# A change to a kernel

A Trainium2 kernel in raw Bass. Each change is traced through the code before it is run; then its result is given, and at the end why.

## The inputs

From the reference program:

~~~python
kernel_name = 'mk_adaln_d1_jaxref_r8_479349'
_drawn_inputs = setup_inputs
def setup_inputs(seed: int=0):
    np.random.seed(seed)
    _w = jnp.asarray
    def _L0_attn_setup():
        import jax, jax.numpy as jnp
        import numpy as np
        B, S, H = (4, 256, 256)
        key = jax.random.key(seed)
        k1, k2, k3 = jax.random.split(key, 3)
        xav_qkv = float(np.sqrt(6.0 / (H + 3 * H)))
        xav_out = float(np.sqrt(6.0 / (H + H)))
        return {'hidden_states': jax.random.normal(k1, (B, S, H), dtype=jnp.float32), 'w_qkv': jax.random.uniform(k2, (3 * H, H), minval=-xav_qkv, maxval=xav_qkv, dtype=jnp.float32), 'b_qkv': jnp.zeros((3 * H,), dtype=jnp.float32), 'w_out': jax.random.uniform(k3, (H, H), minval=-xav_out, maxval=xav_out, dtype=jnp.float32), 'b_out': jnp.zeros((H,), dtype=jnp.float32)}
    _L0_attn_in = _L0_attn_setup()
    def _L0_ffn_setup():
        import jax, jax.numpy as jnp
        import numpy as np
        GROUP_SIZE = 64
        def ternary_quant(w_fp32, g=GROUP_SIZE):
            w = w_fp32.astype(jnp.bfloat16)
            w_g = w.reshape(-1, g)
            scale = jnp.clip(jnp.mean(jnp.abs(w_g), axis=-1, keepdims=True), 1e-08, None)
            q = jnp.clip(jnp.round(w_g / scale), -1, 1)
            w_hat = (q * scale).reshape(w.shape)
            return w + jax.lax.stop_gradient(w_hat - w)
        def rms_norm(x):
            eps = jnp.finfo(x.dtype).eps.astype(jnp.float32)
            xf = x.astype(jnp.float32)
            inv = jax.lax.rsqrt(jnp.mean(xf * xf, axis=-1, keepdims=True) + eps)
            return (xf * inv).astype(x.dtype)
        key = jax.random.key(seed)
        k1, k2, k3 = jax.random.split(key, 3)
        B, S, D = (2, 256, 256)
        H = 4 * D
        x = jax.random.normal(k1, (B, S, D), dtype=jnp.float32).astype(jnp.bfloat16)
        w_gate_up = jax.random.normal(k2, (2 * H, D), dtype=jnp.float32) * 0.02
        w_proj = jax.random.normal(k3, (D, H), dtype=jnp.float32) * 0.02
        return {'x': x, 'w_gate_up': w_gate_up, 'w_proj': w_proj}
    _L0_ffn_in = _L0_ffn_setup()
    _L0_c = _w((lambda *s: np.random.randn(*s).astype(np.float32) * 0.05)(2, 256))
    _L0_wmod = _w((lambda *s: np.random.randn(*s).astype(np.float32) * 0.05)(256, 6 * 256) * 256 ** (-0.5))
    _d = {'L0_attn_hidden_states': _L0_attn_in['hidden_states'], 'L0_attn_w_qkv': _L0_attn_in['w_qkv'], 'L0_attn_b_qkv': _L0_attn_in['b_qkv'], 'L0_attn_w_out': _L0_attn_in['w_out'], 'L0_attn_b_out': _L0_attn_in['b_out'], 'L0_ffn_w_gate_up': _L0_ffn_in['w_gate_up'], 'L0_ffn_w_proj': _L0_ffn_in['w_proj'], 'L0_c': _L0_c, 'L0_wmod': _L0_wmod}
    _x0 = _d['L0_attn_hidden_states']
    _d['L0_attn_hidden_states'] = jax.random.normal(jax.random.fold_in(jax.random.key(seed), 1), (2, 512, 256), dtype=_x0.dtype)
    del _x0
    return _d
def setup_inputs(seed=0):
    import zlib
    import numpy as np
    out = dict(_drawn_inputs(seed))
    spreads = {'L0_attn_b_qkv': (0.0, 0.333), 'L0_attn_b_out': (0.0, 0.338)}
    factors = {}
    for name, (base, spread) in spreads.items():
        noise = np.random.default_rng([zlib.crc32(name.encode()), seed]).standard_normal(out[name].shape)
        drawn = base * np.exp(spread * noise) if base else spread * noise
        out[name] = jnp.asarray(drawn.astype(out[name].dtype))
    for name, factor in factors.items():
        out[name] = (out[name] * factor).astype(out[name].dtype)
    return out
~~~

## The kernel

This version passes the check below. Parts that the changes do not touch are left out, as marked.

~~~python
import concourse.bass as bass
from concourse import mybir
from contextlib import ExitStack
F32 = mybir.dt.float32
F32R = mybir.dt.float32r
BF16 = mybir.dt.bfloat16
FP16 = mybir.dt.float16
ALU = mybir.AluOpType
ACT = mybir.ActivationFunctionType
AX = mybir.AxisListType
P = 128
B, S, D = 2, 512, 256
HID = 4 * D
TB = S // P
NT = B * TB
DC = D // P
HT = HID // P
GROUP = 64
CH = 1024
NG = CH // GROUP
GU_CHUNKS = 2 * HID * D // (P * CH)
PR_CHUNKS = D * HID // (P * CH)
NCH = GU_CHUNKS + PR_CHUNKS
CT = HT // PR_CHUNKS
STAGE = 4
WARM = 5
SCALE = 1.0 / 16.0
LN_EPS = 1e-5
RMS_EPS = 2.0 ** -23
MIN_SCALE = 1.0011717677116394e-08
MAGIC = 1.5 * 2.0 ** 23
SPLIT = 1.0 + 2.0 ** -9
SA, CA, GA, SB, CB, GB = range(6)
RATIO_STEPS = 6
QORDER = [0, 2, 1, 3, 4, 5]
BLOCKS = [(0, 0), (1, 0), (0, 1), (1, 1)]
HIDDEN = [(c, b, t) for c, b in BLOCKS for t in range(CT)]
W_T_AFTER = [2, 3, 4, 6]
W_T_AFTER_HIDDEN = [4, 13]
MS0_AFTER = 9
_ORDER = [
    ("cols", 6), ("A", 0), ("vecs", 1), ("modA", 6), ("woT", 7), ("zT", 0, 0, 4), ("zT", 0, 1, 5),
    ("modG", 6), ("T", 0, 0, 2), ("T", 0, 1, 3), ("M", 0), ("cbo", 6), ("gaB", 4), ("V", 0, 6), ("V", 1, 7),
    ("S", 0, 0), ("S", 1, 1), ("V", 2, 6), ("V", 3, 7), ("zT", 1, 0, 4), ("zT", 1, 1, 5),
    ("T", 1, 0, 2), ("T", 1, 1, 3), ("gcbB", 4), ("V", 4, 6), ("V", 5, 7), ("V", 6, 6), ("V", 7, 7),
]
for _n in range(NT):
    _ORDER.append(("PT", _n, 2 + _n % 2))
    if _n + 2 < NT:
        _ORDER.append(("S", _n + 2, _n % 2))
    _ORDER.append(("PV", _n, 6 + _n % 2))
    if _n == 1:
        _ORDER += [("modB", 4), ("gbB", 5)]
    if _n == 5:
        _ORDER += [("z2T", 0, 0, 4), ("z2T", 0, 1, 5)]
    if _n in W_T_AFTER:
        _ORDER.append(("wT", QORDER[W_T_AFTER.index(_n)], 4 + _n % 2))
for _u in range(len(HIDDEN)):
    _ORDER += [("gate", _u, _u % 2), ("up", _u, 2 + _u % 2)]
    if _u == 2:
        _ORDER += [("z2T", 1, 0, 4), ("z2T", 1, 1, 5)]
    if _u in W_T_AFTER_HIDDEN:
        _ORDER.append(("wT", QORDER[len(W_T_AFTER) + W_T_AFTER_HIDDEN.index(_u)], 4 + _u % 2))
    if _u == MS0_AFTER:
        _ORDER.append(("ms", 0, 4))
for _n in range(NT):
    _ORDER.append(("Y", _n, 6 + _n % 2))
    if _n == 1:
        _ORDER.append(("ms", 1, 5))
USES, BEFORE, _last = {}, {}, {}
for _u in _ORDER:
    _bank, _use = _u[-1], _u[:-1]
    USES[_use] = (_bank, sum(1 for _b, _ in USES.values() if _b == _bank))
    if _bank in _last:
        BEFORE[_use] = _last[_bank]
    _last[_bank] = _use
def build(nc, x_d, wqkv_d, bqkv_d, wout_d, bout_d, wgu_d, wpr_d, c_d, wmod_d, out_d):
    ctx = ExitStack()
    with ctx:
        attention = ExitStack()
        def sb(name, shape, dt=F32, scope=ctx):
            return scope.enter_context(nc.sbuf_tensor(name, shape, dt))
        def sem(name):
            return ctx.enter_context(nc.semaphore(name))
# ... lines 85 to 88 left out
        ones = sb("ones", [P, P])
        rows = sb("rows", [6, D])
        cols = sb("cols_sb", [P, 2, DC, 6])
        ec = sb("ec", [P, 2, B])
# ... lines 93 to 95 left out
        modc = sb("modc", [P, 6, DC, B])
        gabs = sb("gabs", [P, DC, B])
        gsgn = sb("gsgn", [P, DC, B])
        cbo = sb("cbo", [P, DC])
        gcb = sb("gcb", [P, DC, B])
        diag = sb("diag", [P, 4, P])
        diag2 = sb("diag2", [P, 4, P])
        gaB = sb("gaB_sb", [P, B, D])
        gcbB = sb("gcbB_sb", [P, B, D])
        gbB = sb("gbB_sb", [P, B, D])
# ... lines 106 to 126 left out
        wq = sb("wq", [P, NCH, CH], BF16)
        gsum = sb("gsum", [P, NCH, NG])
        gscale = sb("gscale", [P, NCH, NG], BF16)
        ginv = sb("ginv", [P, NCH, NG])
        quant = sb("quant", [P, 2, CH], FP16)
# ... lines 132 to 141 left out
        A = sb("A_sb", [P, DC, D], scope=attention)
        M = sb("M_sb", [P, DC, D + 2], scope=attention)
        hT = sb("hT", [P, DC, B, S], scope=attention)
        TT = sb("TT", [P, DC, B, S], scope=attention)
        V = sb("V_sb", [P, NT, D], scope=attention)
# ... lines 147 to 156 left out
        bank = [ctx.enter_context(nc.psum_tensor(f"bank{k}", [P, 512], F32)) for k in range(8)]
        bank_written = [sem(f"bank_written{k}") for k in range(8)]
        d_rows = sem("d_rows")
        d_x = [sem(f"d_x{k}") for k in range(2 * B)]
        d_wqk, d_wv, d_wout = sem("d_wqk"), sem("d_wv"), sem("d_wout")
        d_modA, d_modG, d_modB = sem("d_modA"), sem("d_modG"), sem("d_modB")
# ... lines 163 to 175 left out
        s_cbo = sem("s_cbo")
# ... lines 177 to 179 left out
        s_modB = sem("s_modB")
        s_A = sem("s_A")
# ... lines 182 to 185 left out
        s_B = sem("s_B")
# ... lines 187 to 200 left out
        s_ratio = sem("s_ratio")
# ... lines 202 to 212 left out
        s_out = sem("s_out")
        def written(eng, *use):
            k, n = USES[use]
            eng.wait_ge(bank_written[k], n + 1)
            return bank[k]
        def reader_done(name, *at):
            if name in ("S", "PT", "PV", "V", "gate", "up", "Y", "ms"):
                return {"S": s_prob, "PT": s_probT, "PV": s_res, "V": s_V, "gate": s_sg, "up": s_g,
                        "Y": s_y, "ms": s_msq}[name], at[0] + 1
            if name in ("zT", "T", "z2T"):
                return {"zT": s_hT, "T": s_T, "z2T": s_h2}[name], DC * at[0] + at[1] + 1
            if name == "wT":
                return s_wT, QORDER.index(at[0]) + 1
            return {"cols": (s_cols, 1), "modA": (s_mod, 1), "modG": (s_mod, 2), "modB": (s_mod, 3), "A": (s_A, 1),
                    "woT": (s_woT, 1), "vecs": (s_vecs, 1), "M": (s_M, 1), "cbo": (s_cbo, 1),
                    "gaB": (s_B, 1), "gcbB": (s_B, 2), "gbB": (s_B, 3)}[name]
        def added(u):
            return sum(1 for c, b, t in HIDDEN[:u + 1] if c * CT + t)
        block = ctx.enter_context(nc.Block())
        @block.sync
        def _(sp):
            x_v = x_d.rearrange("b (p i) d -> b p (i d)", p=P)
            wmod_v = wmod_d.rearrange("(p k) n -> p k n", p=P)
            wqkv_v = wqkv_d.rearrange("(m p j) d -> p m (j d)", m=3, p=P)
            wqkv_s = wqkv[:, :, :, :].rearrange("p m j d -> p m (j d)")
            def load_x(b):
                for half in range(2):
                    i = TB // 2 * half
                    sp.dma_start(x[:, b * TB + i:b * TB + i + 2, :].rearrange("p i d -> p (i d)"),
                                 x_v[b, :, i * D:(i + 2) * D]).then_inc(d_x[2 * b + half], 16)
            sp.dma_start(wqkv_s[:, 0:2, :], wqkv_v[:, 0:2, :]).then_inc(d_wqk, 16)
            load_x(0)
            sp.dma_start(wmod[:, :, 0:2 * D], wmod_v[:, :, 0:2 * D]).then_inc(d_modA, 16)
            sp.dma_start(wout[:, :, :], wout_d.rearrange("(o p) d -> p o d", p=P)).then_inc(d_wout, 16)
            sp.dma_start(wmod[:, :, 2 * D:3 * D], wmod_v[:, :, 2 * D:3 * D]).then_inc(d_modG, 16)
            sp.dma_start(wqkv_s[:, 2, :], wqkv_v[:, 2, :]).then_inc(d_wv, 16)
            load_x(1)
            gu_v = wgu_d.rearrange("(c p t) d -> c p (t d)", p=P, t=CT)
            pr_v = wpr_d.rearrange("(o p) h -> o p h", p=P)
            for k, c in enumerate(QORDER):
                if k == 2:
                    sp.dma_start(wmod[:, :, 3 * D:6 * D], wmod_v[:, :, 3 * D:6 * D]).then_inc(d_modB, 16)
                if k >= STAGE:
                    sp.wait_ge(s_cast, k - STAGE + 1)
                src = gu_v[c] if c < GU_CHUNKS else pr_v[c - GU_CHUNKS]
                sp.dma_start(raw[:, k % STAGE, :], src).then_inc(d_w[k], 16)
            out_v = out_d.rearrange("b (p i) d -> b p (i d)", p=P)
            for n in range(0, NT, 2):
                sp.wait_ge(s_out, n + 2)
                b, i = n // TB, n % TB
                sp.dma_start(out_v[b, :, i * D:(i + 2) * D],
                             x[:, n:n + 2, :].rearrange("p i d -> p (i d)")).then_inc(d_out, 16)
            sp.wait_ge(d_out, 16 * NT // 2)
        @block.gpsimd
        def _(pool):
# ... lines 268 to 273 left out
            pool.wait_ge(s_pool, 2)
            pool.tensor_scalar(identb[:, :], ident[:, :], 1.0, None, ALU.mult).then_inc(s_const, 1)
            chain = [2]
            def link(ins):
                chain[0] += 1
                ins.then_inc(s_pool, 1)
                pool.wait_ge(s_pool, chain[0])
            pool.wait_ge(s_const, 3)
            def rstd_of(b):
                t = slice(b * TB, b * TB + TB)
                pool.wait_ge(s_mv, b + 1)
                link(pool.tensor_scalar(ve[:, t], mv[:, t, 1], LN_EPS, None, ALU.add))
                pool.tensor_tensor(rstd[:, t], ve[:, t], nhalf[:, t], ALU.pow).then_inc(s_rstd, 1)
            def add_bias(n):
                pool.wait_ge(s_B, 2)
                pool.wait_ge(s_z, n + 1)
                pool.tensor_tensor(x[:, n, :], x[:, n, :], gcbB[:, n // TB, :], ALU.add).then_inc(s_xb, 1)
            def rstd2_of(n):
                pool.wait_ge(s_mv2, n + 1)
                link(pool.tensor_scalar(ve2[:, n:n + 1], mv2[:, n, 1:2], LN_EPS, None, ALU.add))
                pool.tensor_tensor(rstd2[:, n:n + 1], ve2[:, n:n + 1], nhalf[:, n:n + 1],
                                   ALU.pow).then_inc(s_rstd2, 1)
            def rms_of(b):
                t = slice(b * TB, b * TB + TB)
                pool.wait_ge(s_msq, b + 1)
                pool.tensor_tensor(rms[:, t], msq[:, t], nhalf[:, t], ALU.pow).then_inc(s_rms, 1)
            def straight_through(k, step):
                w, t = wq[:, QORDER[k], :], what[:, k % 2, :]
                if step == 0:
                    pool.wait_ge(s_what, k + 1)
                    pool.tensor_tensor(t, t, w, ALU.subtract).then_inc(s_tern, 1)
                else:
                    pool.wait_ge(s_tern, 2 * k + 1)
                    pool.tensor_tensor(w, w, t, ALU.add).then_inc(s_tern, 1)
            rstd_of(0)
            rstd_of(1)
            add_bias(0)
            straight_through(0, 0)
            straight_through(0, 1)
            add_bias(1)
            straight_through(1, 0)
            straight_through(1, 1)
            for n in range(NT):
                if n + 2 < NT:
                    add_bias(n + 2)
                rstd2_of(n)
                k = 2 + n // 2
                if n < 6 and n % 2:
                    straight_through(k, 0)
                    straight_through(k, 1)
            for u, (c, b, t) in enumerate(HIDDEN):
                if u in (5, 9):
                    straight_through(5, u // 9)
                if c * CT + t == 0:
                    continue
                pool.wait_ge(s_sq, u + 1)
                ins = pool.tensor_tensor(acc[:, b, :], acc[:, b, :], sq[:, u % 2, :], ALU.add)
                ins.then_inc(s_acc, 1)
                pool.wait_ge(s_acc, added(u))
                if u == MS0_AFTER + 1:
                    rms_of(0)
            rms_of(1)
        @block.scalar
        def _(act):
            act.dma_start(rows[0:2, :], c_d).then_inc(d_rows, 16)
            act.dma_start(rows[2:5, :], bqkv_d.rearrange("(r d) -> r d", r=3)).then_inc(d_rows, 16)
            act.dma_start(rows[5:6, :], bout_d.rearrange("(r d) -> r d", r=1)).then_inc(d_rows, 16)
            act.wait_ge(s_cols, 1)
            act.activation(ec[:, :, :], cols[:, 0, :, 0:2], ACT.Exp, scale=-1.0).then_inc(s_ec, 1)
            def h_chunk(b, dc):
                ps = written(act, "zT", b, dc)
                if b == 0 and dc == 0:
                    act.wait_ge(s_modA, 1)
                ins = act.activation(hT[:, dc, b, :], ps[:, :], ACT.Identity, bias=modc[:, SA, dc, b:b + 1],
                                     scale=modc[:, CA, dc, b:b + 1])
                ins.then_inc(s_hT, 1)
            def t_chunk(b, dc):
                ps = written(act, "T", b, dc)
                if b == 0 and dc == 0:
                    act.wait_ge(s_vecs, 1)
                ins = act.activation(TT[:, dc, b, :], ps[:, :], ACT.Identity, bias=uk[:, dc:dc + 1])
                ins.then_inc(s_T, 1)
            def spread(name, dst):
                ps = written(act, name)
                ins = act.activation(dst[:, :, :].rearrange("p b d -> p (b d)"), ps[:, :], ACT.Copy)
                ins.then_inc(s_B, 1)
            def exponentials(n):
                ps = written(act, "S", n)
                act.wait_ge(s_nb, n + 1)
                if n >= 2:
                    written(act, "PT", n - 2)
                ins = act.activation(prob[:, n % 2, :], ps[:, :], ACT.Exp, bias=nbias[:, n:n + 1],
                                     scale=SCALE, accum_out=rsum[:, n:n + 1])
                ins.then_inc(s_prob, 1)
            def prob_t(n):
                ps = written(act, "PT", n)
                if n >= 2:
                    written(act, "PV", n - 2)
                ins = act.activation(probT[:, n % 2, :, :].rearrange("p k q -> p (k q)"), ps[:, :], ACT.Copy)
                ins.then_inc(s_probT, 1)
            def cast(k):
                act.wait_ge(d_w[k], 16)
                act.activation(wq[:, QORDER[k], :], raw[:, k % STAGE, :], ACT.Copy).then_inc(s_cast, 1)
            def h2_chunk(b, dc):
                ps = written(act, "z2T", b, dc)
                if b == 0 and dc == 0:
                    act.wait_ge(s_modB, 1)
                if b == 1:
                    act.wait_ge(s_lo, dc + 1)
                ins = act.activation(h2[:, dc, :], ps[:, :], ACT.Identity, bias=modc[:, SB, dc, b:b + 1],
                                     scale=modc[:, CB, dc, b:b + 1])
                ins.then_inc(s_h2, 1)
                act.wait_ge(s_h2, DC * b + dc + 1)
                act.activation(h2hi[:, dc, b, :], h2[:, dc, :], ACT.Copy).then_inc(s_hi, 1)
            def w_t(c):
                ps = written(act, "wT", c)[:, :].bitcast(BF16)
                if c < GU_CHUNKS:
                    dst = wguT[:, c, :, :, :].rearrange("p d t h -> p (d t h)")
                    ins = act.activation(dst, ps, ACT.Copy)
                else:
                    oc = c - GU_CHUNKS
                    ins = act.activation(wprT[:, :, oc * P:(oc + 1) * P],
                                         ps.rearrange("p (h o) -> p h o", h=HT), ACT.Copy)
                ins.then_inc(s_wT, 1)
            ps = written(act, "woT")
            act.activation(woT[:, :, :].rearrange("p j o -> p (j o)"), ps[:, :], ACT.Copy).then_inc(s_woT, 1)
            h_chunk(0, 0)
            h_chunk(0, 1)
            t_chunk(0, 0)
            t_chunk(0, 1)
            ps = written(act, "M")
            act.activation(M[:, :, 0:D], ps[:, :].rearrange("p (c o) -> p c o", c=DC), ACT.Copy).then_inc(s_M, 1)
            spread("gaB", gaB)
            cast(0)
            cast(1)
            h_chunk(1, 0)
            h_chunk(1, 1)
            exponentials(0)
            t_chunk(1, 0)
            t_chunk(1, 1)
            spread("gcbB", gcbB)
            exponentials(1)
            cast(2)
            for n in range(NT):
                prob_t(n)
                if n + 2 < NT:
                    exponentials(n + 2)
                if n < NCH - 3:
                    cast(n + 3)
                if n == 2:
                    spread("gbB", gbB)
                if n - 1 in W_T_AFTER:
                    w_t(QORDER[W_T_AFTER.index(n - 1)])
                if n == 6:
                    h2_chunk(0, 0)
                    h2_chunk(0, 1)
            def silu(u):
                ps = written(act, "gate", u)
                if u >= 2:
                    act.wait_ge(s_g, u - 1)
                ins = act.activation(sg[:, u % 2, :], ps[:, :], ACT.Silu)
                ins.then_inc(s_sg, 1)
            def halves(u):
                c, b, t = HIDDEN[u]
                act.wait_ge(s_g, u + 1)
                act.activation(ghi[:, b, c * CT + t, :], g32[:, u % 2, :], ACT.Copy).then_inc(s_ghi, 1)
                if c * CT + t == 0:
                    dst = acc[:, b, :]
                else:
                    dst = sq[:, u % 2, :]
                    if u >= 3:
                        act.wait_ge(s_acc, added(u - 2))
                act.activation(dst, g32[:, u % 2, :], ACT.Square).then_inc(s_sq, 1)
            silu(0)
            for u in range(1, len(HIDDEN) + 1):
                if u - 2 in W_T_AFTER_HIDDEN:
                    w_t(QORDER[len(W_T_AFTER) + W_T_AFTER_HIDDEN.index(u - 2)])
                if u < len(HIDDEN):
                    silu(u)
# ... lines 453 to 457 left out
        def _(dve):
            chain = [0]
            def link(ins):
                chain[0] += 1
                ins.then_inc(s_dve, 1)
                dve.wait_ge(s_dve, chain[0])
            def stats_of(b):
                for i in range(TB):
                    n = b * TB + i
                    if i % 2 == 0:
                        dve.wait_ge(d_x[2 * b + i // 2], 16)
                    last = dve.bn_stats(stats[:, n, :], x[:, n, :])
                link(last)
                for n in range(b * TB, b * TB + TB):
                    last = dve.bn_aggr(mv[:, n, :], stats[:, n, :])
                last.then_inc(s_mv, 1)
            def normalise(b):
                dve.wait_ge(s_rstd, b + 1)
                for n in range(b * TB, b * TB + TB):
                    dve.tensor_scalar(z[:, n, :], x[:, n, :], mv[:, n, 0:1], rstd[:, n:n + 1],
                                      ALU.subtract, ALU.mult).then_inc(s_z, 1)
            def gate(j):
                link(dve.scalar_tensor_tensor(gabs[:, :, :], modc[:, j, :, :], -1.0, modc[:, j, :, :],
                                              ALU.mult, ALU.max))
                link(dve.tensor_scalar(gabs[:, :, :], gabs[:, :, :], 0.25, None, ALU.max))
                link(dve.tensor_scalar(gsgn[:, :, :], modc[:, j, :, :], 0.0, 2.0, ALU.is_ge, ALU.mult))
                link(dve.scalar_tensor_tensor(modc[:, j, :, :], gsgn[:, :, :], -1.0, gabs[:, :, :],
                                              ALU.add, ALU.mult))
            def diagonals(dst, src):
                for b in range(B):
                    for oc in range(DC):
                        last = dve.tensor_scalar(dst[:, b * DC + oc, :], ident[:, :], src[:, oc, b:b + 1],
                                                 None, ALU.mult)
                last.then_inc(s_diag, 1)
            def values(n):
                ps = written(dve, "V", n)
                if n == 0:
                    dve.wait_ge(s_B, 1)
                dve.tensor_scalar(cqs[:, n:n + 1], ps[:, D:D + 1], bqbk[:, 0:1], SCALE, ALU.add, ALU.mult)
                ins = dve.tensor_tensor(V[:, n, :], ps[:, 0:D], gaB[:, n // TB, :], ALU.mult)
                ins.then_inc(s_V, 1)
            def maximum(n):
                ps = written(dve, "S", n)
                link(dve.reduce_max(rowmax[:, n:n + 1], ps[:, :], AX.X))
                link(dve.tensor_scalar(smax[:, n:n + 1], rowmax[:, n:n + 1], SCALE, cqs[:, n:n + 1],
                                       ALU.mult, ALU.add))
                dve.tensor_scalar(nbias[:, n:n + 1], smax[:, n:n + 1], -1.0, cqs[:, n:n + 1],
                                  ALU.mult, ALU.add).then_inc(s_nb, 1)
            def residual(n):
                dve.wait_ge(s_prob, n + 1)
                link(dve.reciprocal(rinv[:, n:n + 1], rsum[:, n:n + 1]))
                ps = written(dve, "PV", n)
                dve.wait_ge(s_xb, n + 1)
                ins = dve.scalar_tensor_tensor(x[:, n, :], ps[:, 0:D], rinv[:, n:n + 1], x[:, n, :],
                                               ALU.mult, ALU.add)
                ins.then_inc(s_res, 1)
                dve.wait_ge(s_res, n + 1)
                link(dve.bn_stats(stats2[:, n, :], x[:, n, :]))
                dve.bn_aggr(mv2[:, n, :], stats2[:, n, :]).then_inc(s_mv2, 1)
            def normalise2(n):
                dve.wait_ge(s_rstd2, n + 1)
                dve.tensor_scalar(z[:, n, :], x[:, n, :], mv2[:, n, 0:1], rstd2[:, n:n + 1],
                                  ALU.subtract, ALU.mult).then_inc(s_z2, 1)
            def each_of(v, c):
                return v[:, c, :].unsqueeze(2).to_broadcast([P, NG, GROUP])
            def groups(v):
                return v.rearrange("p (g n) -> p g n", n=GROUP)
            def ratio(k):
                c = QORDER[k]
                w = wq[:, c, :]
                done_steps = RATIO_STEPS * k
                dve.wait_ge(s_cast, k + 1)
                dve.tensor_reduce(gsum[:, c, :], groups(w), AX.X, ALU.add, apply_absolute_value=True)\
                   .then_inc(s_ratio, 1)
                dve.wait_ge(s_ratio, done_steps + 1)
                dve.tensor_scalar(gscale[:, c, :], gsum[:, c, :], 1.0 / GROUP, MIN_SCALE, ALU.mult, ALU.max)\
                   .then_inc(s_ratio, 1)
                dve.wait_ge(s_ratio, done_steps + 2)
                dve.reciprocal(ginv[:, c, :], gscale[:, c, :]).then_inc(s_ratio, 1)
                dve.wait_ge(s_ratio, done_steps + 3)
                if k >= 2:
                    dve.wait_ge(s_what, k - 1)
                dve.scalar_tensor_tensor(groups(quant[:, k % 2, :]), groups(w), 1.0 / SPLIT, each_of(ginv, c),
                                         ALU.mult, ALU.mult).then_inc(s_ratio, 1)
                q = quant[:, k % 2, :]
                dve.wait_ge(s_ratio, done_steps + 4)
                dve.tensor_scalar(q, q, MAGIC, MAGIC, ALU.add, ALU.subtract).then_inc(s_ratio, 1)
                dve.wait_ge(s_ratio, done_steps + 5)
                dve.tensor_scalar(q, q, 1.0, -1.0, ALU.min, ALU.max).then_inc(s_ratio, 1)
            def scaled(k):
                dve.wait_ge(s_ratio, RATIO_STEPS * (k + 1))
                if k >= 2:
                    dve.wait_ge(s_tern, 2 * (k - 1))
                dve.tensor_tensor(groups(what[:, k % 2, :]), groups(quant[:, k % 2, :]),
                                  each_of(gscale, QORDER[k]), ALU.mult).then_inc(s_what, 1)
            def modulation(part, first, last, ready=None):
                ps = written(dve, ("modA", "modG", "modB")[part])
                ins = dve.tensor_copy(modc[:, first:last, :, :].rearrange("p j c b -> p (j c b)"),
                                      ps[:, 0:(last - first) * DC * B])
                ins.then_inc(s_mod, 1)
                dve.wait_ge(s_mod, part + 1)
                if ready is not None:
                    slot = first + 1
                    dve.tensor_scalar(modc[:, slot, :, :], modc[:, slot, :, :], 1.0, None, ALU.add)\
                       .then_inc(ready, 1)
            def lower(b):
                for dc in range(DC):
                    dve.wait_ge(s_hi, DC * b + dc + 1)
                    dve.tensor_tensor(h2lo[:, dc, b, :], h2[:, dc, :], h2hi[:, dc, b, :].bitcast(F32),
                                      ALU.subtract).then_inc(s_lo, 1)
            ps = written(dve, "cols")
            ins = dve.tensor_copy(cols[:, :, :, :].rearrange("p a k r -> p (a k r)"), ps[:, 0:24])
            ins.then_inc(s_cols, 1)
            dve.wait_ge(s_ec, 1)
            link(dve.tensor_scalar(e1[:, :, :], ec[:, :, :], 1.0, None, ALU.add))
            link(dve.reciprocal(rc[:, :, :], e1[:, :, :]))
            dve.tensor_tensor(sc[:, :, :], cols[:, 0, :, 0:2], rc[:, :, :], ALU.mult).then_inc(s_sc, 1)
            dve.tensor_copy(bqr[:, :, :], cols[:, 0, :, 2:3].to_broadcast([P, 2, P])).then_inc(s_bqr, 1)
            ps = written(dve, "A")
            dve.tensor_copy(A[:, :, :].rearrange("p c e -> p (c e)"), ps[:, :]).then_inc(s_A, 1)
            stats_of(0)
            ps = written(dve, "vecs")
            dve.tensor_copy(uk[:, :], ps[:, 0:2])
            dve.tensor_copy(M[:, :, D:D + 1].rearrange("p c o -> p (c o)"), ps[:, 2:4])
            dve.tensor_copy(bqbk[:, :], ps[:, 4:5]).then_inc(s_vecs, 1)
            modulation(0, SA, CA + 1, s_modA)
            normalise(0)
            modulation(1, GA, GA + 1)
            gate(GA)
            diagonals(diag, modc[:, GA, :, :])
            stats_of(1)
            normalise(1)
            ps = written(dve, "cbo")
            dve.tensor_tensor(cbo[:, :], ps[:, 0:DC], cols[:, 1, :, 5], ALU.add).then_inc(s_cbo, 1)
            dve.wait_ge(s_cbo, 1)
            for oc in range(DC):
                last = dve.tensor_scalar(gcb[:, oc, :], modc[:, GA, oc, :], cbo[:, oc:oc + 1], None, ALU.mult)
            link(last)
            diagonals(diag2, gcb[:, :, :])
            values(0)
            values(1)
            maximum(0)
            maximum(1)
            values(2)
            values(3)
            ratio(0)
            scaled(0)
            for n in range(TB, NT):
                values(n)
                if n == TB:
                    ratio(1)
            for n in range(NT):
                if n + 2 < NT:
                    maximum(n + 2)
                if n == 0:
                    scaled(1)
                if n == 1:
                    modulation(2, SB, GB + 1, s_modB)
                    gate(GB)
                    dve.wait_ge(s_B, 1)
                    diagonals(diag, modc[:, GB, :, :])
                residual(n)
                if n >= 1:
                    normalise2(n - 1)
                k = 2 + n // 2
                if k < NCH and n % 2 == 0:
                    ratio(k)
                elif k < NCH:
                    scaled(k)
                if n == 6:
                    lower(0)
            normalise2(NT - 1)
            def product(u):
                ps = written(dve, "up", u)
                dve.wait_ge(s_sg, u + 1)
                if u >= 2:
                    dve.wait_ge(s_ghi, u - 1)
                    dve.wait_ge(s_sq, u - 1)
                    dve.wait_ge(s_glo, u - 1)
                ins = dve.tensor_tensor(g32[:, u % 2, :], ps[:, :], sg[:, u % 2, :], ALU.mult)
                ins.then_inc(s_g, 1)
            def rest(u):
                c, b, t = HIDDEN[u]
                dve.wait_ge(s_ghi, u + 1)
                dve.tensor_tensor(glo[:, b, c * CT + t, :], g32[:, u % 2, :],
                                  ghi[:, b, c * CT + t, :].bitcast(F32), ALU.subtract).then_inc(s_glo, 1)
            def mean_squares(b):
                ps = written(dve, "ms", b)
                dve.tensor_scalar(msq[:, b * TB:b * TB + TB], ps[:, 0:TB], 1.0 / HID, RMS_EPS,
                                  ALU.mult, ALU.add).then_inc(s_msq, 1)
            product(0)
            for u in range(1, len(HIDDEN) + 1):
# ... lines 650 to 656 left out
            for n in range(NT):
                b = n // TB
                ps = written(dve, "Y", n)
                if n % TB == 0:
                    dve.wait_ge(s_rms, b + 1)
                dve.scalar_tensor_tensor(y[:, n % 2, :], ps[:, 0:D], rms[:, n:n + 1], gbB[:, b, :],
                                         ALU.mult, ALU.mult).then_inc(s_y, 1)
                if n == 1:
                    mean_squares(1)
                dve.wait_ge(s_y, n + 1)
                dve.tensor_tensor(x[:, n, :], x[:, n, :], y[:, n % 2, :], ALU.add).then_inc(s_out, 1)
        @block.tensor
        def _(pe):
            def take(*use):
                k, n = USES[use]
                if n:
                    pe.wait_ge(*reader_done(*BEFORE[use]))
                return bank[k]
            def done(ins, *use):
                ins.then_inc(bank_written[USES[use][0]], 1)
            def z_t(name, b, dc, ready):
                ps = take(name, b, dc)
                for i in range(TB):
                    pe.wait_ge(ready, b * TB + i + 1)
                    ins = pe.transpose(ps[:, i * P:(i + 1) * P], z[:, b * TB + i, dc * P:(dc + 1) * P],
                                       ident[:, :])
                done(ins, name, b, dc)
            def modulation(name, first, last):
                ps = take(name)
                for s in range((last - first) * DC):
                    col = first * D + s * P
                    for k in range(2):
                        ins = pe.matmul(ps[:, s * B:s * B + B], wmod[:, k, col:col + P], sc[:, k, :],
                                        start=(k == 0), stop=(k == 1))
                done(ins, name)
            def q_keys(b, ec_):
                ps = take("T", b, ec_)
                for dc in range(DC):
                    pe.wait_ge(s_hT, DC * b + dc + 1)
                    ins = pe.matmul(ps[:, :], A[:, dc, ec_ * P:(ec_ + 1) * P], hT[:, dc, b, :],
                                    start=(dc == 0), stop=(dc == DC - 1))
                done(ins, "T", b, ec_)
            def values(n):
                b, i = n // TB, n % TB
                ps = take("V", n)
                for dc in range(DC):
                    ins = pe.matmul(ps[:, 0:D + 1], hT[:, dc, b, i * P:(i + 1) * P], M[:, dc, 0:D + 1],
                                    start=(dc == 0), stop=(dc == DC - 1))
                done(ins, "V", n)
            def spread(name, src, k):
                ps = take(name)
                pe.wait_ge(s_diag, k)
                ins = pe.matmul(ps[:, :], ones[:, :], src[:, :, :].rearrange("p s q -> p (s q)"),
                                start=True, stop=True)
                done(ins, name)
            def scores(n):
                b, i = n // TB, n % TB
                ps = take("S", n)
                pe.wait_ge(s_T, DC * (b + 1))
                for dc in range(DC):
                    ins = pe.matmul(ps[:, :], TT[:, dc, b, i * P:(i + 1) * P], hT[:, dc, b, :],
                                    start=(dc == 0), stop=(dc == DC - 1))
                done(ins, "S", n)
            def prob_t(n):
                ps = take("PT", n)
                pe.wait_ge(s_prob, n + 1)
                for k in range(TB):
                    ins = pe.transpose(ps[:, k * P:(k + 1) * P], prob[:, n % 2, k * P:(k + 1) * P], ident[:, :])
                done(ins, "PT", n)
            def context(n):
                b = n // TB
                ps = take("PV", n)
                pe.wait_ge(s_probT, n + 1)
                pe.wait_ge(s_V, TB * (b + 1))
                for k in range(TB):
                    ins = pe.matmul(ps[:, 0:D], probT[:, n % 2, k, :], V[:, b * TB + k, :],
                                    start=(k == 0), stop=(k == TB - 1))
                done(ins, "PV", n)
            def w_t(c):
                ps = take("wT", c)[:, :].bitcast(BF16)
                pe.wait_ge(s_tern, 2 * (QORDER.index(c) + 1))
                for j in range(CH // P):
                    if c < GU_CHUNKS:
                        dc, t = j // CT, j % CT
                        src = wq[:, c, t * D + dc * P:t * D + (dc + 1) * P]
                    else:
                        half, t = j // CT, j % CT
                        src = wq[:, c, half * P * CT + t:(half + 1) * P * CT:CT]
                    ins = pe.transpose(ps[:, j * P:(j + 1) * P], src, identb[:, :])
                done(ins, "wT", c)
# ... lines 747 to 749 left out
            pe.wait_ge(s_const, 3)
            pe.wait_ge(d_rows, 48)
            ps = take("cols")
            for a in range(2):
# ... lines 754 to 787 left out
            pe.wait_ge(d_modG, 16)
            modulation("modG", GA, GA + 1)
            pe.wait_ge(s_A, 1)
            pe.wait_ge(s_hT, DC)
            q_keys(0, 0)
# ... lines 793 to 800 left out
            done(ins, "M")
            ps = take("cbo")
            for oc in range(DC):
                for j in range(2):
                    ins = pe.matmul(ps[:, oc:oc + 1], woT[:, j, oc * P:(oc + 1) * P], cols[:, 0, j, 4:5],
                                    start=(j == 0), stop=(j == 1))
            done(ins, "cbo")
            spread("gaB", diag, 1)
            pe.wait_ge(s_M, 1)
            pe.wait_ge(s_vecs, 1)
            values(0)
            values(1)
            scores(0)
            scores(1)
            values(2)
            values(3)
            z_t("zT", 1, 0, s_z)
            z_t("zT", 1, 1, s_z)
            q_keys(1, 0)
            q_keys(1, 1)
            spread("gcbB", diag2, 2)
            for n in range(TB, NT):
                values(n)
            for n in range(NT):
                prob_t(n)
                if n + 2 < NT:
                    scores(n + 2)
                context(n)
                if n == 1:
                    pe.wait_ge(d_modB, 16)
                    modulation("modB", SB, GB + 1)
                    spread("gbB", diag, 3)
                if n == 5:
                    z_t("z2T", 0, 0, s_z2)
                    z_t("z2T", 0, 1, s_z2)
                if n in W_T_AFTER:
                    w_t(QORDER[W_T_AFTER.index(n)])
            def hidden(name, u, c, b, t):
                ps = take(name, u)
                for dc in range(DC):
                    for h, half in enumerate((h2hi, h2lo)):
                        ins = pe.matmul(ps[:, :], wguT[:, c, dc, t, :], half[:, dc, b, :],
                                        start=(dc == 0 and h == 0), stop=(dc == DC - 1 and h == 1))
                done(ins, name, u)
            last_of = [max(u for u, h in enumerate(HIDDEN) if h[1] == b) for b in range(B)]
            def squares(b):
                ps = take("ms", b)
                pe.wait_ge(s_acc, added(last_of[b]))
                for i in range(TB):
                    ins = pe.matmul(ps[:, i:i + 1], acc[:, b, i * P:(i + 1) * P], ones[:, 0:1],
                                    start=True, stop=True)
                done(ins, "ms", b)
            for u, (c, b, t) in enumerate(HIDDEN):
                if t == 0:
                    if b == 0:
                        pe.wait_ge(s_wT, 2 * c + 2)
                    if c == 0:
                        pe.wait_ge(s_lo, DC * (b + 1))
                hidden("gate", u, c, b, t)
                hidden("up", u, c + PR_CHUNKS, b, t)
                if u == 2:
                    z_t("z2T", 1, 0, s_z2)
                    z_t("z2T", 1, 1, s_z2)
                if u in W_T_AFTER_HIDDEN:
                    w_t(QORDER[len(W_T_AFTER) + W_T_AFTER_HIDDEN.index(u)])
                if u == MS0_AFTER:
                    squares(0)
            pe.wait_ge(s_wT, NCH)
            for n in range(NT):
                b, i = n // TB, n % TB
# ... lines 871 to 880 left out
_INS = ["L0_attn_hidden_states", "L0_attn_w_qkv", "L0_attn_b_qkv", "L0_attn_w_out", "L0_attn_b_out",
        "L0_ffn_w_gate_up", "L0_ffn_w_proj", "L0_c", "L0_wmod"]
_OUT = ((B, S, D), "float32")
def kernel(**inputs):
# ... lines 885 to 890 left out
    for name in _INS:
        a = _np.ascontiguousarray(inputs[name])
        arrays[f"in_{name}"] = a
        args.append(nc.dram_tensor(f"in_{name}", a.shape, _mybir.dt.from_np(a.dtype), kind="ExternalInput").ap())
    out = nc.dram_tensor("out", _OUT[0], _mybir.dt.from_np(_np.dtype(_OUT[1])), kind="ExternalOutput").ap()
# ... lines 896 to 899 left out
~~~

## The check

Each version is built for the chip and then run in the instruction-level simulator with its race detector on. The run must end, and the outputs must be finite and agree with the reference within bounds. A version can fail by a data race, a semaphore race, a deadlock, NaN or inf, wrong values, a read of memory that it has not written, or a refusal by the build. The simulator fills memory that was never written with NaN and refuses most reads of bytes that still belong to an earlier tile. The race detector takes semaphore waits and drains, with what follows from them, as order. Queue order serves between TensorE's matmuls and transposes, except in the row-tile case below; on another engine it does not order a compute instruction's write after an earlier compute instruction's read, whatever the distance. It also counts as data races, when nothing orders them, two engines on one PSUM bank and 32-partition quadrant, reads included; two matmuls from different row tiles of one tiling mode into one bank and quadrant; and two Pool instructions in which different Q7 cores both read or both write the same 16 partitions, the cores being counted from each operand's start partition. A wait on an engine's compute instruction covers its earlier compute instructions. Most reads of SBUF or PSUM bytes last written under another tensor's name are refused, padding included.

## Change 1, to the kernel above

~~~diff
--- before.py
+++ after.py
@@ -23,7 +23,7 @@
 NCH = GU_CHUNKS + PR_CHUNKS
 CT = HT // PR_CHUNKS
 STAGE = 4
-WARM = 5
+WARM = 7
 SCALE = 1.0 / 16.0
 LN_EPS = 1e-5
 RMS_EPS = 2.0 ** -23
@@ -43,6 +43,7 @@
     ("modG", 6), ("T", 0, 0, 2), ("T", 0, 1, 3), ("M", 0), ("cbo", 6), ("gaB", 4), ("V", 0, 6), ("V", 1, 7),
     ("S", 0, 0), ("S", 1, 1), ("V", 2, 6), ("V", 3, 7), ("zT", 1, 0, 4), ("zT", 1, 1, 5),
     ("T", 1, 0, 2), ("T", 1, 1, 3), ("gcbB", 4), ("V", 4, 6), ("V", 5, 7), ("V", 6, 6), ("V", 7, 7),
+    ("modB", 5),
 ]
 for _n in range(NT):
     _ORDER.append(("PT", _n, 2 + _n % 2))
@@ -50,7 +51,7 @@
         _ORDER.append(("S", _n + 2, _n % 2))
     _ORDER.append(("PV", _n, 6 + _n % 2))
     if _n == 1:
-        _ORDER += [("modB", 4), ("gbB", 5)]
+        _ORDER.append(("gbB", 5))
     if _n == 5:
         _ORDER += [("z2T", 0, 0, 4), ("z2T", 0, 1, 5)]
     if _n in W_T_AFTER:
@@ -240,6 +241,9 @@
                     i = TB // 2 * half
                     sp.dma_start(x[:, b * TB + i:b * TB + i + 2, :].rearrange("p i d -> p (i d)"),
                                  x_v[b, :, i * D:(i + 2) * D]).then_inc(d_x[2 * b + half], 16)
+            sp.dma_start(rows[0:2, :], c_d).then_inc(d_rows, 16)
+            sp.dma_start(rows[2:5, :], bqkv_d.rearrange("(r d) -> r d", r=3)).then_inc(d_rows, 16)
+            sp.dma_start(rows[5:6, :], bout_d.rearrange("(r d) -> r d", r=1)).then_inc(d_rows, 16)
             sp.dma_start(wqkv_s[:, 0:2, :], wqkv_v[:, 0:2, :]).then_inc(d_wqk, 16)
             load_x(0)
             sp.dma_start(wmod[:, :, 0:2 * D], wmod_v[:, :, 0:2 * D]).then_inc(d_modA, 16)
@@ -317,10 +321,9 @@
                 if n + 2 < NT:
                     add_bias(n + 2)
                 rstd2_of(n)
-                k = 2 + n // 2
-                if n < 6 and n % 2:
-                    straight_through(k, 0)
-                    straight_through(k, 1)
+                if n in (0, 2, 4):
+                    straight_through(2 + n // 2, 0)
+                    straight_through(2 + n // 2, 1)
             for u, (c, b, t) in enumerate(HIDDEN):
                 if u in (5, 9):
                     straight_through(5, u // 9)
@@ -335,9 +338,6 @@
             rms_of(1)
         @block.scalar
         def _(act):
-            act.dma_start(rows[0:2, :], c_d).then_inc(d_rows, 16)
-            act.dma_start(rows[2:5, :], bqkv_d.rearrange("(r d) -> r d", r=3)).then_inc(d_rows, 16)
-            act.dma_start(rows[5:6, :], bout_d.rearrange("(r d) -> r d", r=1)).then_inc(d_rows, 16)
             act.wait_ge(s_cols, 1)
             act.activation(ec[:, :, :], cols[:, 0, :, 0:2], ACT.Exp, scale=-1.0).then_inc(s_ec, 1)
             def h_chunk(b, dc):
@@ -395,17 +395,19 @@
                     ins = act.activation(wprT[:, :, oc * P:(oc + 1) * P],
                                          ps.rearrange("p (h o) -> p h o", h=HT), ACT.Copy)
                 ins.then_inc(s_wT, 1)
+            ps = written(act, "A")
+            act.activation(A[:, :, :].rearrange("p c e -> p (c e)"), ps[:, :], ACT.Copy).then_inc(s_A, 1)
             ps = written(act, "woT")
             act.activation(woT[:, :, :].rearrange("p j o -> p (j o)"), ps[:, :], ACT.Copy).then_inc(s_woT, 1)
             h_chunk(0, 0)
             h_chunk(0, 1)
+            cast(0)
+            cast(1)
             t_chunk(0, 0)
             t_chunk(0, 1)
             ps = written(act, "M")
             act.activation(M[:, :, 0:D], ps[:, :].rearrange("p (c o) -> p c o", c=DC), ACT.Copy).then_inc(s_M, 1)
             spread("gaB", gaB)
-            cast(0)
-            cast(1)
             h_chunk(1, 0)
             h_chunk(1, 1)
             exponentials(0)
@@ -414,12 +416,13 @@
             spread("gcbB", gcbB)
             exponentials(1)
             cast(2)
+            cast(3)
             for n in range(NT):
                 prob_t(n)
                 if n + 2 < NT:
                     exponentials(n + 2)
-                if n < NCH - 3:
-                    cast(n + 3)
+                if n + 4 < NCH:
+                    cast(n + 4)
                 if n == 2:
                     spread("gbB", gbB)
                 if n - 1 in W_T_AFTER:
@@ -522,24 +525,23 @@
                 return v[:, c, :].unsqueeze(2).to_broadcast([P, NG, GROUP])
             def groups(v):
                 return v.rearrange("p (g n) -> p g n", n=GROUP)
-            def ratio(k):
-                c = QORDER[k]
-                w = wq[:, c, :]
-                done_steps = RATIO_STEPS * k
+            def means(k):
+                c, done_steps = QORDER[k], RATIO_STEPS * k
                 dve.wait_ge(s_cast, k + 1)
-                dve.tensor_reduce(gsum[:, c, :], groups(w), AX.X, ALU.add, apply_absolute_value=True)\
-                   .then_inc(s_ratio, 1)
+                dve.tensor_reduce(gsum[:, c, :], groups(wq[:, c, :]), AX.X, ALU.add,
+                                  apply_absolute_value=True).then_inc(s_ratio, 1)
                 dve.wait_ge(s_ratio, done_steps + 1)
                 dve.tensor_scalar(gscale[:, c, :], gsum[:, c, :], 1.0 / GROUP, MIN_SCALE, ALU.mult, ALU.max)\
                    .then_inc(s_ratio, 1)
                 dve.wait_ge(s_ratio, done_steps + 2)
                 dve.reciprocal(ginv[:, c, :], gscale[:, c, :]).then_inc(s_ratio, 1)
+            def rounded(k):
+                c, q, done_steps = QORDER[k], quant[:, k % 2, :], RATIO_STEPS * k
                 dve.wait_ge(s_ratio, done_steps + 3)
                 if k >= 2:
                     dve.wait_ge(s_what, k - 1)
-                dve.scalar_tensor_tensor(groups(quant[:, k % 2, :]), groups(w), 1.0 / SPLIT, each_of(ginv, c),
+                dve.scalar_tensor_tensor(groups(q), groups(wq[:, c, :]), 1.0 / SPLIT, each_of(ginv, c),
                                          ALU.mult, ALU.mult).then_inc(s_ratio, 1)
-                q = quant[:, k % 2, :]
                 dve.wait_ge(s_ratio, done_steps + 4)
                 dve.tensor_scalar(q, q, MAGIC, MAGIC, ALU.add, ALU.subtract).then_inc(s_ratio, 1)
                 dve.wait_ge(s_ratio, done_steps + 5)
@@ -573,8 +575,6 @@
             link(dve.reciprocal(rc[:, :, :], e1[:, :, :]))
             dve.tensor_tensor(sc[:, :, :], cols[:, 0, :, 0:2], rc[:, :, :], ALU.mult).then_inc(s_sc, 1)
             dve.tensor_copy(bqr[:, :, :], cols[:, 0, :, 2:3].to_broadcast([P, 2, P])).then_inc(s_bqr, 1)
-            ps = written(dve, "A")
-            dve.tensor_copy(A[:, :, :].rearrange("p c e -> p (c e)"), ps[:, :]).then_inc(s_A, 1)
             stats_of(0)
             ps = written(dve, "vecs")
             dve.tensor_copy(uk[:, :], ps[:, 0:2])
@@ -582,11 +582,18 @@
             dve.tensor_copy(bqbk[:, :], ps[:, 4:5]).then_inc(s_vecs, 1)
             modulation(0, SA, CA + 1, s_modA)
             normalise(0)
+            stats_of(1)
             modulation(1, GA, GA + 1)
             gate(GA)
             diagonals(diag, modc[:, GA, :, :])
-            stats_of(1)
             normalise(1)
+            means(0)
+            values(0)
+            values(1)
+            maximum(0)
+            maximum(1)
+            values(2)
+            values(3)
             ps = written(dve, "cbo")
             dve.tensor_tensor(cbo[:, :], ps[:, 0:DC], cols[:, 1, :, 5], ALU.add).then_inc(s_cbo, 1)
             dve.wait_ge(s_cbo, 1)
@@ -594,36 +601,33 @@
                 last = dve.tensor_scalar(gcb[:, oc, :], modc[:, GA, oc, :], cbo[:, oc:oc + 1], None, ALU.mult)
             link(last)
             diagonals(diag2, gcb[:, :, :])
-            values(0)
-            values(1)
-            maximum(0)
-            maximum(1)
-            values(2)
-            values(3)
-            ratio(0)
+            rounded(0)
             scaled(0)
-            for n in range(TB, NT):
-                values(n)
-                if n == TB:
-                    ratio(1)
+            means(1)
+            values(4)
+            values(5)
+            rounded(1)
+            scaled(1)
+            values(6)
+            values(7)
+            modulation(2, SB, GB + 1, s_modB)
+            gate(GB)
+            dve.wait_ge(s_B, 1)
+            diagonals(diag, modc[:, GB, :, :])
+            means(2)
+            rounded(2)
             for n in range(NT):
                 if n + 2 < NT:
                     maximum(n + 2)
-                if n == 0:
-                    scaled(1)
-                if n == 1:
-                    modulation(2, SB, GB + 1, s_modB)
-                    gate(GB)
-                    dve.wait_ge(s_B, 1)
-                    diagonals(diag, modc[:, GB, :, :])
+                if n in (0, 2, 4, 7):
+                    scaled({0: 2, 2: 3, 4: 4, 7: 5}[n])
                 residual(n)
                 if n >= 1:
                     normalise2(n - 1)
-                k = 2 + n // 2
-                if k < NCH and n % 2 == 0:
-                    ratio(k)
-                elif k < NCH:
-                    scaled(k)
+                if n in (0, 2, 5):
+                    means({0: 3, 2: 4, 5: 5}[n])
+                if n in (1, 3, 6):
+                    rounded({1: 3, 3: 4, 6: 5}[n])
                 if n == 6:
                     lower(0)
             normalise2(NT - 1)
@@ -821,14 +825,14 @@
             spread("gcbB", diag2, 2)
             for n in range(TB, NT):
                 values(n)
+            pe.wait_ge(d_modB, 16)
+            modulation("modB", SB, GB + 1)
             for n in range(NT):
                 prob_t(n)
                 if n + 2 < NT:
                     scores(n + 2)
                 context(n)
                 if n == 1:
-                    pe.wait_ge(d_modB, 16)
-                    modulation("modB", SB, GB + 1)
                     spread("gbB", diag, 3)
                 if n == 5:
                     z_t("z2T", 0, 0, s_z2)
~~~

### Trace

1. Hunks in order, no judgement.
 - `WARM = 5` becomes 7; its use is in left-out PE lines.
 - `_ORDER`: `("modB", 5)` is added after the last `V`, and `("modB", 4)` at `_n == 1` is removed; banks 4 and 5.
 - SP now issues the three `rows` DMAs (`d_rows`), and ACT no longer does.
 - Pool: `straight_through(2..4)` moves to n = 0, 2, 4; `what`, `wq`, `s_what`, `s_tern`.
 - ACT: evacuates `A` (bank 0, `s_A`); `cast(0)` and `cast(1)` come earlier; `cast(3)` is before the loop, then `cast(n + 4)`.
 - DVE: `ratio` is split into `means` and `rounded`; the `A` copy is gone; `stats_of(1)` is earlier.
 - DVE: `values(0..3)` and `maximum(0..1)` now precede the `cbo` read; `modulation(2, ...)`, `gate(GB)` and `diagonals(diag, ...)` precede the n loop; `scaled`, `means` and `rounded` are re-spaced.
 - PE: modB's matmuls come before the n loop.

2. WARM. The lines that use it are left out, so nothing is concluded from them.

3. Bank table after the edit. Bank 4: zT(0,0), gaB, zT(1,0), gcbB, wT(0) at n=2, and so on. wT(0)'s predecessor is gcbB, so its `take` waits `s_B` >= 2. Bank 5: zT(0,1), zT(1,1), modB, gbB. modB's `take` waits `s_hT` >= 2*1+1+1 = 4, and gbB's waits `s_mod` >= 3. PE issues modB after `values(7)` and before `prob_t(0)`, as `_ORDER` lists it. The counts agree and the banks are protected.

4. Rows DMAs. Do three DMAs on one semaphore mislead a wait? The only printed wait is `pe.wait_ge(d_rows, 48)`, the full sum, which all 16-step completions together must reach. The Trainium skill's DMA page says only full counts prove landing, and 48 is the full count of all three. The new lines stand at block level, after `load_x` is defined, so each runs once. Closed.

5. `A` on ACT. `written(act, "A")` waits on bank 0's first write. PE reads `A` after `pe.wait_ge(s_A, 1)`, and M in bank 0 has predecessor A, thus `s_A` 1. A ScalarE copy of 512 fp32 columns from PSUM is legal. The DVE copy is removed, so `s_A` still has a single increment. Closed.

6. Casts. `cast(0..3)` use raw slots 0 to 3; `cast(4)` at n=0 uses slot 0, whose second DMA waits `s_cast` >= 1; `cast(5)` at n=1 uses slot 1, whose DMA waits 2. `n + 4 < NCH` with NCH = 4 + 2 = 6 gives n = 0, 1. Six casts in all, as before.

7. Quantisation pipeline. Per k there are 3 increments in `means` and 3 in `rounded`, and no other k lies between a k's two halves: means(0), rounded(0), means(1), rounded(1), means(2), rounded(2), then 3 at n=0/1, 4 at n=2/3, 5 at n=5/6. `RATIO_STEPS * k` stays exact. `scaled(2)` at n=0 waits `s_tern` >= 2, from Pool's `straight_through(0)`, which is before its n loop. `scaled(3)` at n=2 waits 4, `scaled(4)` at n=4 waits 6 (Pool's k=2 at n=0), and `scaled(5)` at n=7 waits 8 (Pool's k=3 at n=2). `rounded(3)` waits `s_what` >= 2 and `rounded(5)` waits 4. Pool's k=2 needs `s_what` 3, and `scaled(2)` precedes `residual(0)`. No cycle here.

8. modB on DVE. `diagonals(diag, ...)` overwrites diag after `dve.wait_ge(s_B, 1)`. That is the ACT read of gaB's output, which followed the PE matmul that read diag. `s_diag` reaches 3 on this third call, the value `spread("gbB", diag, 3)` awaits. PE modB's `d_modB` DMA is issued at k=2, before any `s_cast` wait. Closed.

9. The moved `values(0..3)`. DVE order is now `normalise(1)`, `means(0)`, `values(0)`, `values(1)`, `maximum(0)`, `maximum(1)`, `values(2)`, `values(3)`, then `ps = written(dve, "cbo")` and the `tensor_tensor(cbo[:, :], ...).then_inc(s_cbo, 1)`. Question: does PE's V0 need that increment?
 - Bank 6 in `_ORDER`: `("cols", 6)`, `("modA", 6)`, `("modG", 6)`, `("cbo", 6)`, `("V", 0, 6)`. So USES[V0] = (6, 4) and BEFORE[V0] = ("cbo",).
 - `take("V", 0)` has n = 4, non-zero, and runs `pe.wait_ge(*reader_done("cbo"))`. The name is in none of the tuple tests, so the dictionary returns `(s_cbo, 1)`.
 - DVE `values(0)` starts with `written(dve, "V", 0)`, which waits `bank_written[6]` >= 5. The fifth increment of that semaphore is the one `done(ins, "V", 0)` puts on PE's V0 matmul.
 - PE cannot issue V0 until `s_cbo` is 1, and DVE cannot reach the cbo instruction until V0 is written. Each engine's stream is in program order, so neither wait can be skipped.

10. Could another increment break the cycle? The printed `s_cbo` increment is the DVE one only. Its use as "bank 6 has been read" fits that read, and the bank belongs to cbo until it. Some PE lines are left out, but the four earlier bank-6 uses give `bank_written[6]` = 4, one short of 5. In the former order the cbo read came before `values(0)`, and both waits were met.

11. Does everything before this point run? DVE's earlier waits include those for cols, `s_ec`, vecs, modA and modG, with `s_rstd` from Pool and x's DMAs. PE's `cbo` waits `s_mod` 2, from `modulation(1, ...)`, before the block. gaB waits `s_diag` 1, also earlier on DVE. `means(0)` waits `s_cast` 1, and ACT's `cast(0)` follows `h_chunk(0, 1)`, whose needs precede it. So PE reaches `values(0)` and stops there. ACT goes on through gaB and then blocks at zT(1,0), which PE issues later. Pool stops at `add_bias(0)` waiting `s_B` 2, for gcbB needs `diag2`.

12. Other moves of the change (`maximum(0)`, `maximum(1)` before cbo) only sit behind the same block. No data race or unwritten read was found ahead of it in the printed lines.

13. Weighing. The cycle between PE's `take("V", 0)` on `s_cbo` and DVE's `values(0)` on `bank_written[6]` holds on every schedule and comes early. Nothing found precedes it. The forecast is that the run stops with PE, DVE, ACT, Pool and SP all waiting.

Verdict before the run: it deadlocks (chance of passing: 2 in 100).

### Result

The version deadlocked.

~~~text
DeadlockException: Deadlock detected!
simulate(): machine quiescent with 23 timeline(s) still parked — deadlock:
  Core 0: DVE waits for PE, PE waits for DVE.
  Core 0: DVE is stuck at I-536 (EventSemaphore, just before kernel.py:499): bank_written6 (Sem106) is 4 and must be >= 5. PE I-1085 (Matmult, kernel.py:707) would add 1, but comes 1 instruction after I-1084, where PE is stuck; 11 more instructions would add to it.
  Core 0: PE is stuck at I-1084 (Matmult, kernel.py:707): s_cbo (Sem137) is 0 and must be >= 1. DVE I-561 (TensorTensor, kernel.py:598) would add 1, but comes 15 instructions after I-536, where DVE is stuck.
  Core 0: SP is stuck at I-74 (DMACopy, kernel.py:267): s_out (Sem174) is 0 and must be >= 2. DVE I-953 (TensorTensor, kernel.py:671) would add 1, but comes 223 instructions after I-536, where DVE is stuck; 7 more instructions would add to it.
  Core 0: PL is stuck
~~~

## Trying a fix

Step 9 found this cycle: DVE's bank_written6 at 4, needing 5, is `values(0)`; PE's s_cbo at 0, needing 1, is `take("V", 0)`. The moved DVE calls set it off. The cbo read must precede `values(0)`, matching `_ORDER`; the other moves stay.

~~~diff
--- before.py
+++ after.py
@@ -589,4 +589,6 @@
             normalise(1)
             means(0)
+            ps = written(dve, "cbo")
+            dve.tensor_tensor(cbo[:, :], ps[:, 0:DC], cols[:, 1, :, 5], ALU.add).then_inc(s_cbo, 1)
             values(0)
             values(1)
@@ -595,6 +597,4 @@
             values(2)
             values(3)
-            ps = written(dve, "cbo")
-            dve.tensor_tensor(cbo[:, :], ps[:, 0:DC], cols[:, 1, :, 5], ALU.add).then_inc(s_cbo, 1)
             dve.wait_ge(s_cbo, 1)
             for oc in range(DC):
~~~

The cbo read needs only four writes of bank 6, and its increment then releases PE's V0. The `s_cbo` wait still guards `gcb`. No count or space total changes. Recounting the later `s_B`, `s_tern`, `s_what`, `s_cast` and bank 5 waits finds no second cycle. The risk lies in the left-out `WARM` lines, and in code the deadlock hid: races in the re-spaced quantisation. That leaves a pass likely. Chance of passing: 88 in 100.

The patched version passed the check.

The pass confirms the reordered cbo read in the simulator; it was not run on a chip. The patch cures the fault without an added wait and gives up nothing that could run: PE's V0 already waited for `s_cbo`. The `gcb` and `diag2` work stays behind `values(3)`, as the change placed it. The pass leaves open what the left-out `WARM` lines do.

## Why change 1 failed

The rule comes from the code's bank chain: a bank's reader must stand, on its own engine, ahead of any wait for that bank's next use. Before the change DVE read cbo ahead of `values(0)`, so both waits could be met. After the patch PE still writes V0 only once cbo's columns are read. A chip would hang on the failing version too, since both are semaphore waits in program order (not run).

The trace in hindsight. The forecast was right. Steps 9 and 10 decided it and hold: step 9 set the two waits against DVE's program order, and step 10's count for bank 6 is the one in the message. Step 2 left `WARM` open because its use is not printed, and the same value in the patched version settles that doubt for the check. The pass also supports steps 3 to 8 on the bank 5 move, the rows DMAs, the casts and the re-spaced quantisation, which the patched version keeps unchanged.

To carry over. When evacuations are reordered on an engine while PSUM banks are reused in a fixed order, list each bank's uses and check that the reader of one use is issued before its own engine waits for the next use of that bank, or for anything that can come only after that use.
